# A change to a kernel

A Trainium2 kernel in raw Bass. Each change is traced through the code before it is run; then its result is given, and at the end why.

## The inputs

From the reference program:

~~~python
kernel_name = 'mk_conv_seq_d2_conv_nchw256_r2_7018dc'
~~~

The reference program's inputs, by name, type and shape:

~~~text
x: float32 [4, 128, 32, 32]
L0_conv_W_in1: float32 [512, 128]
L0_conv_conv_w1: float32 [256, 4]
L0_conv_conv_b1: float32 [256]
L0_conv_W_x1: float32 [40, 256]
L0_conv_W_dt1: float32 [256, 8]
L0_conv_b_dt1: float32 [256]
L0_conv_A_log1: float32 [256, 16]
L0_conv_D_skip1: float32 [256]
L0_conv_W_out1: float32 [128, 256]
L0_conv_W_in2: float32 [512, 128]
L0_conv_conv_w2: float32 [256, 4]
L0_conv_conv_b2: float32 [256]
L0_conv_W_x2: float32 [40, 256]
L0_conv_W_dt2: float32 [256, 8]
L0_conv_b_dt2: float32 [256]
L0_conv_A_log2: float32 [256, 16]
L0_conv_D_skip2: float32 [256]
L0_conv_W_out2: float32 [128, 256]
L1_conv_gamma0: float32 [128]
L1_conv_beta0: float32 [128]
L1_conv_w0: float32 [128, 128, 3, 3]
L1_conv_gamma1: float32 [128]
L1_conv_beta1: float32 [128]
L1_conv_w1: float32 [128, 128, 3, 3]
~~~

## The kernel

This version passes the check below. Parts that the changes do not touch are left out, as marked.

~~~python
from contextlib import ExitStack
import concourse.bass as bass
from concourse import mybir
ALU = mybir.AluOpType
ACT = mybir.ActivationFunctionType
AX = mybir.AxisListType
F32 = mybir.dt.float32
BF16 = mybir.dt.bfloat16
NB, C, H, W = 4, 128, 32, 32
HW = H * W
D = C
L = W
E_IN = 2 * D
HALVES = E_IN // 128
NST = 16
RANK = D // 16
VECTORS = 3
KCONV = 4
TOKENS = NB * HW
CHUNK = 512
CSEQ = CHUNK // L
BLOCKS = CHUNK // 128
MAMBAS = 2
CHUNKS_PER_IMAGE = HW // CHUNK
ITEMS_PER_IMAGE = CHUNKS_PER_IMAGE * MAMBAS
ITEMS = NB * ITEMS_PER_IMAGE
LAST = ITEMS * NST
BC = 2 * NST
PARTS = 3
LPAD = KCONV - 1
TAPS = 9
EPS = 1e-5
HP, WP = H + 2, W + 2
TILES = NB * 2
ROWS = H // 2
WCOUNT = C * C * TAPS
SLOTS = 8
PAIRS = 2
PRODUCTS = 2
FAR = 1e33
A_LEAST = 1e-30
TURNED = (2, 5, 8, 11, 14)
PLAIN = tuple(s for s in range(NST) if s not in TURNED)
POOL_C = (2, 3, 5, 8, 9, 11, 14, 15)
DVE_C = tuple(s for s in range(NST) if s not in POOL_C)
B_GROUPS = ((0, 1), (3, 4), (6, 7), (9, 10), (12, 13), (15,))
C_GROUPS = tuple((s, s + 1) for s in range(0, NST, 2))
PE_TAPS = {14: ((2, 0), (2, 1)), 15: ((2, 2), (2, 3)), 0: ((1, 4), (1, 5)), 1: ((1, 6),), 2: ((1, 7),)}
PE_SUMS = {0: (-3,), 1: (-2,), 2: (-1,), 3: (0,), 4: (1,), 5: (2,), 6: (3,), 7: (4,), 8: (5,), 9: (6,), 10: (7,),
           11: (8,), 12: (9,), 13: (10,), 14: (11,), 15: (12,)}
PE_OUT = {10: (0,), 11: (1, 2), 12: (3,)}
POOL_B = {0: (4,), 2: (6,), 3: (7,), 5: (9,), 6: (10,), 8: (12,), 9: (13,), 11: (15,), 13: (16,), 14: (17,), 15: (19,)}
ACT_TURNED = {0: (2,), 1: (5,), 7: (8,), 10: (11,), 13: (14,)}
ACT_PRODUCTS = {1: (5,), 2: (8,), 8: (11,), 10: (14,), 14: (18,)}
AT_POST = 3
AT_SILU = 3
AT_Z = 4
AT_DBC = 5
AT_DT = 6
AT_EXP = 7
AT_LOST = 8
AT_LN = 9
AT_ADD = 10
AT_U = 11
AT_TURN = (12, 13)
AT_OUT = 13
AT_KERNELS = (11, 12, 13)
AT_STATS = 8
def before(states, n):
    return n // NST * len(states) + sum(s < n % NST for s in states)
def mamba_conv_kernel(nc, t, out):
    x = t["x"]
    ctx = ExitStack()
    with ctx:
        def sb(name, shape, dt=F32):
            return ctx.enter_context(nc.sbuf_tensor(name, shape, dt))
        def sem(name):
            return ctx.enter_context(nc.semaphore(name))
        ident = sb("ident", [128, 128])
# ... lines 80 to 85 left out
        def staged(columns):
            raw_used[0] += columns
            assert raw_used[0] <= SLOTS * HALVES * CHUNK
            return raw[:, raw_used[0] - columns:raw_used[0]]
        XROWS = BC + RANK
# ... lines 91 to 99 left out
        w_x = [sb(f"w_x{m}", [128, HALVES, XROWS]) for m in range(2)]
# ... lines 101 to 106 left out
        a_neg = [sb(f"a_neg{m}", [128, HALVES, NST]) for m in range(2)]
# ... lines 108 to 124 left out
        X_IMAGE = (HW // L) * (LPAD + L)
        res = [x_flat[:, b * X_IMAGE:b * X_IMAGE + HW] for b in range(NB)]
        xc = [sb(f"xc{m}", [128, HALVES, CHUNK]) for m in range(2)]
        gate = [sb(f"gate{m}", [128, HALVES, CHUNK]) for m in range(2)]
        dt = [sb(f"dt{m}", [128, HALVES, CHUNK]) for m in range(2)]
        u = sb("u", [128, HALVES, CHUNK])
        u_tok = sb("u_tok", [128, BLOCKS, E_IN])
        b_tok = [sb(f"b_tok{m}", [128, BLOCKS, NST]) for m in range(2)]
        product = [sb(f"product{j}", [128, BLOCKS, E_IN]) for j in range(PRODUCTS)]
        dbc = sb("dbc", [XROWS, CHUNK])
        sp_e = sb("sp_e", [128, HALVES, CHUNK])
        sp_l = sb("sp_l", [128, HALVES, CHUNK])
        b_wide = sb("b_wide", [128, len(PLAIN), CHUNK])
        c_wide = sb("c_wide", [128, NST, CHUNK])
        c_flat = c_wide[:, :, :].rearrange("p s n -> p (s n)")
        PAD_WORDS = NB * HP * WP // 2
# ... lines 141 to 143 left out
        bc_rows = [nc.dram_tensor(f"bc_rows{j}", [BC, CHUNK], F32, kind="Internal").ap() for j in range(2)]
# ... lines 145 to 150 left out
        banks = ctx.enter_context(nc.psum_tensor("bank", [128, 8, CHUNK], F32))
        bank = [banks[:, i, :] for i in range(8)]
        pair = [banks[:, HALVES * j:HALVES * j + HALVES, :] for j in range(PAIRS)]
        y_sum = banks[:, 4:6, :]
        work = [bank[6], bank[7]]
# ... lines 156 to 176 left out
        taps_mm = sem("taps_mm")
        z_mm = sem("z_mm")
        dbc_mm = sem("dbc_mm")
        b_tok_mm = sem("b_tok_mm")
        dt_mm = sem("dt_mm")
        u_tok_mm = sem("u_tok_mm")
        xc_ready = sem("xc_ready")
        gate_ready = sem("gate_ready")
        dbc_ready = sem("dbc_ready")
        b_tok_ready = sem("b_tok_ready")
        abs_ready = sem("abs_ready")
        relu_ready = sem("relu_ready")
        exp_ready = sem("exp_ready")
# ... lines 190 to 193 left out
        dt_ready = sem("dt_ready")
        u_ready = sem("u_ready")
        dt_far = sem("dt_far")
        u_tok_ready = sem("u_tok_ready")
        product_ready = sem("product_ready")
        turned_input = sem("turned_input")
        turned_decay = sem("turned_decay")
        rows_stored = sem("rows_stored")
        b_loaded = [sem(f"b_loaded{q}") for q in range(len(B_GROUPS))]
        c_loaded = [sem(f"c_loaded{q}") for q in range(len(C_GROUPS))]
        plain_decay = sem("plain_decay")
        plain_input = sem("plain_input")
        scanned = sem("scanned")
        output_dve = sem("output_dve")
        output_pool = sem("output_pool")
# ... lines 209 to 227 left out
        def wait(eng, semaphore, count):
            if count > 0:
                eng.wait_ge(semaphore, count)
        def wait_output(eng, n):
            if n % NST in POOL_C:
                wait(eng, output_pool, before(POOL_C, n + 1))
            else:
                wait(eng, output_dve, before(DVE_C, n + 1))
        def wait_pair_free(eng, n):
            last = n - PAIRS
            if last < 0:
                return
            if last % NST in POOL_C:
                wait(eng, scanned, last + 1)
            else:
                wait(eng, output_dve, before(DVE_C, last + 1))
        def wait_slot_free(eng, n):
            wait(eng, summed, n - SLOTS + 1)
        def image_output(k):
            half = k % ITEMS_PER_IMAGE
            return half if k >= ITEMS_PER_IMAGE and half < 2 else None
        def outputs_before(k):
            return 2 * (k // ITEMS_PER_IMAGE - 1) + k % ITEMS_PER_IMAGE
        def inner(part, n):
            b, r = n // 2, ROWS * (n % 2)
            return pad[part][:, b, 1 + r:1 + r + ROWS, 1:1 + W]
        def tile(n):
            return state[:, n % SLOTS, :, :]
        def flat(halves):
            return halves.rearrange("p h n -> p (h n)")
        def over_halves(row):
            return row.unsqueeze(1).to_broadcast([128, HALVES, CHUNK])
        def res_half(n):
            return res[n // 2][:, n % 2 * CHUNK:(n % 2 + 1) * CHUNK]
        def load_x_tokens(eng, first, last):
            rows = x.rearrange("b c h w -> (b c h w)").rearrange("(a p d) -> p a d", p=128, d=D)
            a, b = first * CHUNK // 128, last * CHUNK // 128
            eng.dma_start(x_tok[:, a:b, :], rows[:, a:b, :]).then_inc(load_x, 16)
        def load_matrices(eng, m):
            s, w = str(m + 1), t[f"L0_conv_W_x{m + 1}"]
            eng.dma_start(w_in_raw[m][:, :, :],
                          t[f"L0_conv_W_in{s}"].rearrange("(a p) d -> p a d", p=128)).then_inc(load_w[m], 16)
            eng.dma_start(w_x_raw[m][0:BC, :], w[RANK:RANK + BC, :]).then_inc(load_w[m], 16)
            eng.dma_start(w_x_raw[m][BC:XROWS, :], w[0:RANK, :]).then_inc(load_w[m], 16)
            rows = t[f"L0_conv_W_out{s}"].rearrange("c (h i q) -> c i h q", h=HALVES, i=2)
            for i in range(2):
                eng.dma_start(w_out_raw[m][:, 128 * i:128 * i + 128].rearrange("c (h q) -> c h q", h=HALVES),
                              rows[:, i, :, :]).then_inc(load_w[m], 16)
# ... lines 276 to 287 left out
        W_LOADS = 16 * (1 + 2 + 2 + 1 + 1 + VECTORS + 1)
        K_LOADS = 16 * 2 * 3
# ... lines 290 to 301 left out
        def x_group(g):
            return ("x", g, [x_tok[:, 4 * g + a, :] for a in range(4)], 128, (0, 128),
                    x_t[:, g * CSEQ:(g + 1) * CSEQ, LPAD:])
        GROUPS = [*weight_groups(0), x_group(0)]
        FIRST = len(GROUPS)
        GROUPS += [*weight_groups(1), *(x_group(g) for g in range(1, TOKENS // CHUNK))]
        NG = len(GROUPS)
        assert FIRST % 2 == 0 and NG % 2 == 0 and NG - FIRST <= NST - 2
        X_LOADS = [1, 2] + [3] * (TOKENS // CHUNK - 2)
        QUARTERS = [(0, 0), (1, 1), (0, 1), (1, 0)]
        SETUP_BANKS = 3
        def setup_bank(g):
            return bank[3 + g % SETUP_BANKS]
        def setup_copy(eng, copy, g, done):
            what, _, sources, cols, (lo, hi), target = GROUPS[g]
            src = setup_bank(g)[lo:hi, 0:cols * len(sources)]
            if what == "x":
                src = src.rearrange("p (q l) -> p q l", l=L)
            if what == "z":
                src = src.rearrange("p (h i q) -> p h i q", h=HALVES, i=2)
            eng.wait_ge(setup_mm, g + 1)
            copy(target, src).then_inc(done, 1)
        @block.sync
        def _(sp):
# ... lines 326 to 329 left out
            for n in range(2):
                sp.dma_start(k_raw[n], t[f"L1_conv_w{n}"].rearrange("o i a b -> o (i a b)")).then_inc(load_k, 16)
                sp.dma_start(gamma[n][:, :], t[f"L1_conv_gamma{n}"].rearrange("(p a) -> p a", a=1)).then_inc(load_k, 16)
                sp.dma_start(beta[n][:, :], t[f"L1_conv_beta{n}"].rearrange("(p a) -> p a", a=1)).then_inc(load_k, 16)
            def store_rows(k):
                if k >= 2:
                    for q in range(len(B_GROUPS)):
                        sp.wait_ge(b_loaded[q], 16 * (k - 1))
                    for q in range(len(C_GROUPS)):
                        sp.wait_ge(c_loaded[q], 16 * (k - 1))
                sp.wait_ge(dbc_ready, k + 1)
                sp.dma_start(bc_rows[k % 2], dbc[0:BC, :]).then_inc(rows_stored, 16)
                sp.wait_ge(rows_stored, 16 * (k + 1))
            def spread(wide, first, k, row, count, loaded):
                sp.dma_start(wide[:, first:first + count, :].rearrange("p s n -> p (s n)"),
                             bc_rows[k % 2][row:row + count, :].rearrange("s n -> (s n)").unsqueeze(0)
                             .to_broadcast([128, count * CHUNK])).then_inc(loaded, 16)
            def spread_b(k, q):
                states = B_GROUPS[q]
                if k > 0:
                    sp.wait_ge(plain_input, before(PLAIN, NST * (k - 1) + states[-1] + 1))
                spread(b_wide, PLAIN.index(states[0]), k, states[0], len(states), b_loaded[q])
            def spread_c(k, q):
                if k > 0:
                    for s in C_GROUPS[q]:
                        wait_output(sp, NST * (k - 1) + s)
                spread(c_wide, C_GROUPS[q][0], k, NST + C_GROUPS[q][0], len(C_GROUPS[q]), c_loaded[q])
            for k in range(ITEMS):
                store_rows(k)
                spread_b(k, 0)
                spread_b(k, 1)
                spread_c(k, 0)
                spread_b(k, 2)
                spread_c(k, 1)
                spread_c(k, 2)
                spread_b(k, 3)
                spread_c(k, 3)
                spread_b(k, 4)
                spread_c(k, 4)
                spread_c(k, 5)
                spread_b(k, 5)
                spread_c(k, 6)
                spread_c(k, 7)
                if k % ITEMS_PER_IMAGE == ITEMS_PER_IMAGE - 1:
                    b = k // ITEMS_PER_IMAGE
                    sp.wait_ge(z_mm, 2 * (k + 1))
                    sp.dma_start(res[b], x[b].rearrange("c h w -> c (h w)")).then_inc(load_res[b], 16)
            for n in range(TILES):
                sp.wait_ge(y_ready, n + 1)
                b, half = n // 2, n % 2
                sp.dma_start(out[b].rearrange("c h w -> c (h w)")[:, half * CHUNK:(half + 1) * CHUNK],
                             res_half(n)).then_inc(y_stored, 16)
            sp.wait_ge(y_stored, 16 * TILES)
        @block.gpsimd
        def _(pool):
            for m in (ident, ident16):
                pool.memset(m[:, :], 0.0).then_inc(consts, 1)
            pool.wait_ge(consts, 2)
            for m in (ident, ident16):
                pool.affine_select(out=m[:, :], in_=m[:, :], compare_op=ALU.not_equal, fill=1.0, base=0,
                                   pattern=[[-1, 128]], channel_multiplier=1).then_inc(identities, 1)
            pool.memset(ones[:, :], 1.0).then_inc(consts, 1)
            pool.memset(ident2[:, :], 0.0).then_inc(consts, 1)
            for i in range(2):
                pool.wait_ge(consts, 4)
                if i > 0:
                    pool.wait_ge(twin_ready, i)
                pool.affine_select(out=ident2[:, :], in_=ident2[:, :], compare_op=ALU.not_equal, fill=1.0,
                                   base=-64 * i, pattern=[[-1, 64]], channel_multiplier=1).then_inc(twin_ready, 1)
            def times_b(n):
                if n >= LAST:
                    return
                k, s = n // NST, n % NST
                wait(pool, u_ready, k + 1)
                group = next(q for q in range(len(B_GROUPS)) if s in B_GROUPS[q])
                wait(pool, b_loaded[group], 16 * (k + 1))
                wait_slot_free(pool, n)
                pool.tensor_tensor(tile(n), u[:, :, :], over_halves(b_wide[:, PLAIN.index(s), :]),
                                   ALU.mult).then_inc(plain_input, 1)
            def times_c(n):
                if n < 0 or n % NST not in POOL_C:
                    return
                wait(pool, scanned, n + 1)
                wait(pool, c_loaded[n % NST // 2], 16 * (n // NST + 1))
                pool.tensor_tensor(tile(n), tile(n), over_halves(c_wide[:, n % NST, :]),
                                   ALU.mult).then_inc(output_pool, 1)
            def prepare(k, s):
                if k >= ITEMS:
                    return
                m = k % 2
                if s == AT_LOST:
                    wait(pool, lost_ready, k + 1)
                    wait(pool, relu_ready, 2 * k + 2)
                    pool.tensor_tensor(sp_l[:, :, :], dt[m][:, :, :], sp_l[:, :, :],
                                       ALU.subtract).then_inc(rest_ready, 1)
                if s == AT_U:
                    wait(pool, dt_ready, k + 1)
                    wait(pool, xc_ready, 2 * k + 2)
                    wait(pool, u_tok_mm, 2 * k)
                    wait(pool, plain_input, before(PLAIN, NST * k))
                    pool.tensor_tensor(u[:, :, :], dt[m][:, :, :], xc[m][:, :, :], ALU.mult).then_inc(u_ready, 1)
                    wait(pool, u_ready, k + 1)
                    pool.memset(dt[m][:, :, :].rearrange("p h (q l) -> p (h q) l", l=L)[:, :, 0:1],
                                FAR).then_inc(dt_far, 1)
            for k in range(-1, ITEMS):
                for s in range(NST):
                    n = NST * k + s
                    times_c(n - 1)
                    for b in POOL_B.get(s, ()):
                        if NST * k + b >= 0:
                            times_b(NST * k + b)
                    prepare(k + 1, s)
            times_c(LAST - 1)
            pool.wait_ge(output_pool, before(POOL_C, LAST))
            pool.wait_ge(output_dve, before(DVE_C, LAST))
            for part in range(PARTS):
                pool.memset(pad[part][:, :, 0:HP:HP - 1, :], 0.0).then_inc(pads_zero, 1)
                pool.memset(pad[part][:, :, 1:HP - 1, 0:WP:WP - 1], 0.0).then_inc(pads_zero, 1)
        @block.scalar
        def _(act):
            def copy(o, i_):
                return act.activation(o, i_, ACT.Copy)
            load_x_tokens(act, 0, 1)
            for m in range(2):
                load_vectors(act, m)
            def a_log(m):
                act.wait_ge(load_w[m], W_LOADS)
                act.activation(a_neg[m][:, :, :], a_neg[m][:, :, :], ACT.Exp).then_inc(a_exp, 1)
            def kernels(s):
                if s == AT_KERNELS[0] - 1:
                    act.wait_ge(load_k, K_LOADS)
                    for n in range(2):
                        act.activation(k_sign[n], k_raw[n], ACT.Sign).then_inc(k_signed, 1)
                if s in AT_KERNELS[:2]:
                    n = AT_KERNELS.index(s)
                    act.wait_ge(k_mm, n + 1)
                    copy(k_t[n][:, 0:8, :].rearrange("p a e -> p (a e)"), work[0].bitcast(BF16)).then_inc(k_copied, 1)
            def plain_decays(n):
                if n >= LAST or n % NST in TURNED:
                    return
                k, s = n // NST, n % NST
                wait(act, dt_far, k + 1)
                wait_pair_free(act, n)
                for h in range(HALVES):
                    act.activation(pair[n % PAIRS][:, h, :], dt[k % 2][:, h, :], ACT.Exp,
                                   scale=a_neg[k % 2][:, h, s:s + 1]).then_inc(plain_decay, 1)
            def turned_decays(n):
                if n >= LAST:
                    return
                k, s = n // NST, n % NST
                wait(act, dt_far, k + 1)
                wait_slot_free(act, n)
                for h in range(HALVES):
                    act.activation(tile(n)[:, h, :], dt[k % 2][:, h, :], ACT.Exp,
                                   scale=a_neg[k % 2][:, h, s:s + 1]).then_inc(turned_decay, 1)
            def products(n):
                if n >= LAST:
                    return
                k, s = n // NST, n % NST
                j = before(TURNED, n)
                wait(act, u_tok_ready, 2 * k + 2)
                wait(act, b_tok_ready, k + 1)
                wait(act, turned_input, j - PRODUCTS + 1)
                for blk in range(BLOCKS):
                    act.activation(product[j % PRODUCTS][:, blk, :], u_tok[:, blk, :], ACT.Identity,
                                   scale=b_tok[k % 2][:, blk, s:s + 1]).then_inc(product_ready, 1)
            def prepare(k, s):
                if k >= ITEMS:
                    return
                m = k % 2
                if s == AT_SILU:
                    wait(act, u_ready, k - 1)
                    for h in range(HALVES):
                        wait(act, taps_mm, 2 * k + h + 1)
                        act.activation(xc[m][:, h, :], work[h], ACT.Silu, bias=conv_b[m][:, h:h + 1]).then_inc(xc_ready, 1)
                if s == AT_Z:
                    wait(act, gated, k - 1)
                    for h in range(HALVES):
                        wait(act, z_mm, 2 * k + h + 1)
                        act.activation(gate[m][:, h, :], work[h], ACT.Silu).then_inc(gate_ready, 1)
                    act.preload_act_table_set("natural_log_exp_and_others")
                if s == AT_DBC:
                    wait(act, dbc_mm, k + 1)
                    wait(act, rows_stored, 16 * k)
                    copy(dbc[:, :], work[0][0:XROWS, :]).then_inc(dbc_ready, 1)
                    wait(act, b_tok_mm, k + 1)
                    wait(act, product_ready, BLOCKS * len(TURNED) * (k - 1))
                    copy(b_tok[m][:, :, :].rearrange("p a n -> p (a n)"),
                         work[1][:, 0:BLOCKS * NST]).then_inc(b_tok_ready, 1)
                if s == AT_DT:
                    wait(act, lost_ready, k)
                    wait(act, ln_ready, k)
                    wait(act, plain_decay, HALVES * len(PLAIN) * (k - 1))
                    wait(act, turned_decay, HALVES * len(TURNED) * (k - 1))
                    for h in range(HALVES):
                        wait(act, dt_mm, 2 * k + h + 1)
                        act.activation(sp_e[:, h, :], work[h], ACT.Abs, bias=b_dt[m][:, h:h + 1]).then_inc(abs_ready, 1)
                        act.activation(dt[m][:, h, :], work[h], ACT.Relu, bias=b_dt[m][:, h:h + 1]).then_inc(relu_ready, 1)
                if s == AT_EXP:
                    wait(act, abs_ready, 2 * k + 2)
                    act.activation(sp_e[:, :, :], sp_e[:, :, :], ACT.Exp, scale=-1.0).then_inc(exp_ready, 1)
                    wait(act, exp_ready, k + 1)
                    wait(act, relu_ready, 2 * k + 2)
                    act.activation(works, sp_e[:, :, :], ACT.Identity, bias=1.0).then_inc(one_ready, 1)
                if s == AT_LN:
                    wait(act, lost_ready, k + 1)
                    act.activation(works, sp_e[:, :, :], ACT.Ln, bias=1.0).then_inc(ln_ready, 1)
                if s in AT_TURN:
                    j = AT_TURN.index(s)
                    wait(act, u_tok_mm, 2 * k + j + 1)
                    wait(act, product_ready, BLOCKS * len(TURNED) * k)
                    copy(u_tok[:, 2 * j:2 * j + 2, :].rearrange("p a d -> p (a d)"), work[1]).then_inc(u_tok_ready, 1)
            a_log(0)
            for g in range(0, FIRST, 2):
                setup_copy(act, copy, g, setup_act)
            act.wait_ge(setup_dve, FIRST // 2)
            for k in range(-1, ITEMS):
                for s in range(NST):
# ... lines 548 to 553 left out
                        act.wait_ge(a_ready, 2)
                        act.wait_ge(setup_dve, NG // 2)
                    if n + 1 >= 0:
                        plain_decays(n + 1)
                    for e in ACT_TURNED.get(s, ()):
                        if k >= 0:
                            turned_decays(NST * k + e)
                    prepare(k + 1, s)
                    for e in ACT_PRODUCTS.get(s, ()):
                        if NST * k + e >= 0:
                            products(NST * k + e)
                    if k == 0:
                        kernels(s)
            for layer in range(2):
# ... lines 568 to 570 left out
                else:
                    act.activation(bn_tmp[:, 0:1], mv[:, 1:2], ACT.Sqrt, bias=eps[:, 0:1],
                                   scale=k_mean_sq[:, 0:1]).then_inc(bn_std, 1)
                act.wait_ge(bn_ready, layer + 1)
                def normalized(n, target, three_d):
                    src = res_half(n) if layer == 0 else bank[n][:, :]
                    if three_d:
                        src = src.rearrange("p (r w) -> p r w", w=W)
                    return act.activation(target, src, ACT.Relu, bias=bn_b[layer][:, 0:1],
                                          scale=bn_a[layer][:, 0:1])
                if layer == 0:
                    act.wait_ge(pads_zero, 2 * PARTS)
                for first in range(0, TILES, 2):
                    for n in (first, first + 1):
                        normalized(n, inner(0, n), True).then_inc(act_hi, 1)
                    for n in (first, first + 1):
                        g = TILES * layer + n
# ... lines 588 to 591 left out
        def _(dve):
# ... lines 593 to 596 left out
            def scale_taps(m):
                dve.wait_ge(load_w[m], W_LOADS)
                for h in range(HALVES):
                    dve.tensor_tensor(w_tap_raw[m][:, h, :, :],
                                      w_in_raw[m][:, h, :].unsqueeze(1).to_broadcast([128, KCONV, 128]),
                                      conv_w[m][:, h, :].unsqueeze(2).to_broadcast([128, KCONV, 128]),
                                      ALU.mult).then_inc(taps_ready, 1)
            def negate(m):
                dve.wait_ge(a_exp, m + 1)
                dve.tensor_scalar(a_neg[m][:, :, :], a_neg[m][:, :, :], A_LEAST, -1.0, ALU.max,
                                  ALU.mult).then_inc(a_ready, 1)
            scale_taps(0)
            negate(0)
# ... lines 610 to 612 left out
            def kernels(s):
                if s == AT_KERNELS[0]:
                    dve.wait_ge(load_k, K_LOADS)
                if s in AT_KERNELS[:2]:
                    n = AT_KERNELS.index(s)
                    dve.tensor_reduce(k_abs[:, n:n + 1], k_raw[n], AX.X, ALU.add,
                                      apply_absolute_value=True).then_inc(k_summed, 1)
                if s == AT_KERNELS[2]:
                    dve.wait_ge(k_mm, 3)
                    for n in range(2):
                        dve.tensor_copy(k_t[n][:, 8, :],
                                        work[0][:, 64 * n:64 * n + 64].bitcast(BF16)).then_inc(k_copied, 1)
                    dve.tensor_scalar(k_mean[:, :], work[0][:, 256:258], 1.0 / WCOUNT, None,
                                      ALU.mult).then_inc(k_mean_ready, 1)
                    dve.wait_ge(k_mean_ready, 1)
                    dve.tensor_tensor(k_mean_sq[:, :], k_mean[:, :], k_mean[:, :], ALU.mult).then_inc(k_mean_ready, 1)
            def scan(n):
                s = n % NST
                if s in TURNED:
                    wait(dve, turned_decay, HALVES * before(TURNED, n + 1))
                    wait(dve, turned_input, before(TURNED, n + 1))
                    decay, source = tile(n), pair[n % PAIRS]
                else:
                    wait(dve, plain_input, before(PLAIN, n + 1))
                    wait(dve, plain_decay, HALVES * before(PLAIN, n + 1))
                    decay, source = pair[n % PAIRS], tile(n)
                target = tile(n) if s in POOL_C else pair[n % PAIRS]
                dve.tensor_tensor_scan(flat(target), flat(decay), flat(source), 0.0,
                                       ALU.mult, ALU.add).then_inc(scanned, 1)
            def times_c(n):
                k, s = n // NST, n % NST
                if s in POOL_C:
                    return
                wait(dve, c_loaded[s // 2], 16 * (k + 1))
                wait(dve, scanned, n + 1)
                dve.tensor_tensor(tile(n), pair[n % PAIRS], over_halves(c_wide[:, s, :]),
                                  ALU.mult).then_inc(output_dve, 1)
            def prepare(k, s):
                if k >= ITEMS:
                    return
                m = k % 2
                if s == AT_LOST:
                    wait(dve, one_ready, k + 1)
                    wait(dve, dt_ready, k)
                    dve.scalar_tensor_tensor(sp_l[:, :, :], works, 1.0, sp_e[:, :, :],
                                             ALU.subtract, ALU.subtract).then_inc(lost_ready, 1)
                if s == AT_ADD:
                    wait(dve, ln_ready, k + 1)
                    wait(dve, rest_ready, k + 1)
                    dve.tensor_tensor(dt[m][:, :, :], works, sp_l[:, :, :], ALU.add).then_inc(dt_ready, 1)
            def post(k):
                m, j, b = k % 2, k // 2 % 2, k // ITEMS_PER_IMAGE
                wait(dve, summed, NST * (k + 1))
                wait(dve, gate_ready, 2 * k + 2)
                if b >= 2:
                    wait(dve, out_mm, 2 * (b - 1))
                dve.tensor_tensor(y_gated[b % 2][:, 2 * m:2 * m + 2, j * CHUNK:(j + 1) * CHUNK], y_sum,
                                  gate[m][:, :, :], ALU.mult).then_inc(gated, 1)
            def skip_diagonal(m):
                dve.wait_ge(twin_ready, 2)
                dve.wait_ge(setup_dve, (5 + FIRST * m) // 2 + 1)
                for h in range(HALVES):
                    dve.tensor_scalar(d_diag[m][:, h, :], ident2[:, :], d_skip[m][:, h:h + 1], None,
                                      ALU.mult).then_inc(diag_ready, 1)
            def add_output(b, part, bank_):
                wait(dve, out_mm, 2 * b + part + 1)
                if part == 0:
                    dve.wait_ge(load_res[b], 16)
                dst = res_half(2 * b + part)
                dve.tensor_tensor(dst, dst, bank_, ALU.add).then_inc(res_added, 1)
            def statistics(layer, n):
                if layer == 0:
                    dve.wait_ge(res_added, n // 2 * 2 + 2)
                    src = res_half(n)
                else:
                    dve.wait_ge(conv_mm, n + 1)
                    src = bank[n][:, :]
                dve.bn_stats(stats[:, n, :], src).then_inc(stat_done, 1)
# ... lines 691 to 755 left out
        def _(pe):
# ... lines 757 to 771 left out
            def kernels(s):
                if s == AT_KERNELS[0]:
                    pe.wait_ge(dt_ready, 2)
                    pe.wait_ge(k_signed, 2)
                if s in AT_KERNELS[1:]:
                    pe.wait_ge(k_copied, s - AT_KERNELS[0])
                if s in AT_KERNELS[:2]:
                    taps = k_sign[AT_KERNELS.index(s)].rearrange("p (i q) -> p q i", q=TAPS)
                    for q in range(8):
                        mm = pe.transpose(work[0][:, 64 * q:64 * q + 64].bitcast(BF16), taps[:, q, :], ident16[:, :])
                    mm.then_inc(k_mm, 1)
                if s == AT_KERNELS[2]:
                    for n in range(2):
                        taps = k_sign[n].rearrange("p (i q) -> p q i", q=TAPS)
                        pe.transpose(work[0][:, 64 * n:64 * n + 64].bitcast(BF16), taps[:, 8, :], ident16[:, :])
                    pe.wait_ge(k_summed, 2)
                    pe.matmul(work[0][:, 256:258], ones[:, :], k_abs[:, :]).then_inc(k_mm, 1)
            def by_sequence(psum):
                return psum.rearrange("p (q l) -> p q l", l=L)
            def chunk_of(k, first):
                return x_t[:, k // 2 * CSEQ:(k // 2 + 1) * CSEQ, first:first + L]
            def project(k, part):
# ... lines 794 to 800 left out
                    if k == 2:
                        pe.wait_ge(k_copied, 4)
                        pe.wait_ge(k_mean_ready, 1)
                if part == KCONV:
                    wait(pe, u_tok_ready, 2 * k)
                mm = pe.matmul(by_sequence(work[h]), w_tap[k % 2][:, h, tap, :], chunk_of(k, tap),
                               start=(tap == 0), stop=(tap == KCONV - 1))
                if tap == KCONV - 1:
                    mm.then_inc(taps_mm, 1)
            def turn_input(n):
                if n % NST not in TURNED:
                    return
                j = before(TURNED, n)
                wait(pe, product_ready, BLOCKS * (j + 1))
                wait_pair_free(pe, n)
                for blk in range(BLOCKS):
                    for h in range(HALVES):
                        mm = pe.transpose(pair[n % PAIRS][:, h, 128 * blk:128 * blk + 128],
                                          product[j % PRODUCTS][:, blk, 128 * h:128 * h + 128], ident[:, :])
                mm.then_inc(turned_input, 1)
            def sum_quarter(b, h, weights, source, first, last):
                rows = slice(64 * b, 64 * b + 64)
                return pe.matmul(y_sum[64 * h:64 * h + 64, b, :], weights[rows, :], source[rows, h, :],
                                 start=first, stop=last)
            def sum_states(n):
                if n < 0:
                    return
                k, m = n // NST, n // NST % 2
                if n % NST == 0:
                    wait(pe, gated, k)
                    wait(pe, xc_ready, 2 * k + 2)
                    if k < 2:
                        pe.wait_ge(diag_ready, HALVES * (m + 1))
                    for b, h in QUARTERS:
                        sum_quarter(b, h, d_diag[m][:, h, :], xc[m], True, False)
                wait_output(pe, n)
                for b, h in QUARTERS:
                    mm = sum_quarter(b, h, ident2[:, :], tile(n), False, n % NST == NST - 1)
                mm.then_inc(summed, 1)
            def prepare(k, s):
                if k >= ITEMS:
                    return
                m = k % 2
                if s == AT_Z:
                    for h in range(HALVES):
                        wait(pe, xc_ready, 2 * k + h + 1)
                        pe.matmul(by_sequence(work[h]), w_z[m][:, h, :], chunk_of(k, LPAD)).then_inc(z_mm, 1)
                if s == AT_DBC:
                    wait(pe, gate_ready, 2 * k + 1)
                    for h in range(HALVES):
                        mm = pe.matmul(work[0][0:XROWS, :], w_x[m][:, h, :], xc[m][:, h, :],
                                       start=(h == 0), stop=(h == HALVES - 1))
                    mm.then_inc(dbc_mm, 1)
                    wait(pe, gate_ready, 2 * k + 2)
                    for blk in range(BLOCKS):
                        for h in range(HALVES):
                            mm = pe.matmul(work[1][:, NST * blk:NST * blk + NST], xc[m][:, h, 128 * blk:128 * blk + 128],
                                           w_x[m][:, h, 0:NST], start=(h == 0), stop=(h == HALVES - 1),
                                           skip_group_check=True)
                    mm.then_inc(b_tok_mm, 1)
                if s == AT_DT:
                    wait(pe, dbc_ready, k + 1)
                    for h in range(HALVES):
                        if h == 1:
                            wait(pe, b_tok_ready, k + 1)
                        pe.matmul(work[h], w_dt[m][BC:, 128 * h:128 * h + 128], dbc[BC:, :]).then_inc(dt_mm, 1)
                if s in AT_TURN:
                    j = AT_TURN.index(s)
                    if j == 0:
                        wait(pe, u_ready, k + 1)
                    else:
                        wait(pe, u_tok_ready, 2 * k + 1)
                    for i in range(2):
                        for h in range(HALVES):
                            mm = pe.transpose(work[1][:, E_IN * i + 128 * h:E_IN * i + 128 * h + 128],
                                              u[:, h, 128 * (2 * j + i):128 * (2 * j + i) + 128], ident[:, :])
                    mm.then_inc(u_tok_mm, 1)
            def project_out(b, r, place):
                q = r % 4
                wait(pe, gated, ITEMS_PER_IMAGE * (b + 1))
                for g in range(4):
                    mm = pe.matmul(place[:, 128 * q:128 * q + 128],
                                   y_gated[b % 2][:, g, r:HW:8], w_out[g // 2][:, g % 2, :],
                                   start=(g == 0), stop=(g == 3), skip_group_check=True)
                if q == 3:
                    mm.then_inc(out_mm, 1)
            pe.wait_ge(identities, 2)
            pe.wait_ge(zeros, 3)
# ... lines 889 to 894 left out
            for k in range(-1, ITEMS):
                for s in range(NST):
# ... lines 897 to 901 left out
                        pe.wait_ge(consts, 4)
                        pe.wait_ge(setup_act, NG // 2)
                        pe.wait_ge(setup_dve, NG // 2)
                    if k >= 0 and n + 1 < LAST:
                        turn_input(n + 1)
                    for j in PE_SUMS.get(s, ()):
                        sum_states(NST * k + j)
                    prepare(k + 1, s)
# ... lines 910 to 923 left out
            for layer in range(2):
                for n in range(TILES):
                    b, r = n // 2, ROWS * (n % 2)
                    for part in range(PARTS):
                        if n % 2 == 0:
                            pe.wait_ge((act_hi, act_mid, act_lo)[part], TILES * layer + n + 2)
                            if layer == 1 and part == 0:
                                pe.wait_ge(act_full, TILES + n + 2)
# ... lines 932 to 936 left out
_INS = ['x'] + [f'L0_conv_{n}{m}' for m in (1, 2) for n in
                ('W_in', 'conv_w', 'conv_b', 'W_x', 'W_dt', 'b_dt', 'A_log', 'D_skip', 'W_out')] + \
       [f'L1_conv_{n}' for n in ('gamma0', 'beta0', 'w0', 'gamma1', 'beta1', 'w1')]
def kernel(**inputs):
# ... lines 941 to 946 left out
    for name in _INS:
        a = _np.ascontiguousarray(inputs[name])
        arrays[f"in_{name}_dram"] = a
        tensors[name] = nc.dram_tensor(f"in_{name}_dram", a.shape, _mybir.dt.from_np(a.dtype),
                                       kind="ExternalInput").ap()
    out = nc.dram_tensor("out_0_dram", (NB, C, H, W), F32, kind="ExternalOutput").ap()
# ... lines 953 to 956 left out
~~~

## The check

Each version is built for the chip and then run in the instruction-level simulator with its race detector on. The run must end, and the outputs must be finite and agree with the reference within bounds. A version can fail by a data race, a semaphore race, a deadlock, NaN or inf, wrong values, a read of memory that it has not written, or a refusal by the build. The simulator fills memory that was never written with NaN and refuses most reads of bytes that still belong to an earlier tile. The race detector takes semaphore waits and drains, with what follows from them, as order. Queue order serves between TensorE's matmuls and transposes, except in the row-tile case below; on another engine it does not order a compute instruction's write after an earlier compute instruction's read, whatever the distance. It also counts as data races, when nothing orders them, two engines on one PSUM bank and 32-partition quadrant, reads included; two matmuls from different row tiles of one tiling mode into one bank and quadrant; and two Pool instructions in which different Q7 cores both read or both write the same 16 partitions, the cores being counted from each operand's start partition. A wait on an engine's compute instruction covers its earlier compute instructions. Most reads of SBUF or PSUM bytes last written under another tensor's name are refused, padding included.

## Change 1, to the kernel above

~~~diff
--- before.py
+++ after.py
@@ -19,7 +19,6 @@
 TOKENS = NB * HW
 CHUNK = 512
 CSEQ = CHUNK // L
-BLOCKS = CHUNK // 128
 MAMBAS = 2
 CHUNKS_PER_IMAGE = HW // CHUNK
 ITEMS_PER_IMAGE = CHUNKS_PER_IMAGE * MAMBAS
@@ -36,22 +35,17 @@
 WCOUNT = C * C * TAPS
 SLOTS = 8
 PAIRS = 2
-PRODUCTS = 2
 FAR = 1e33
 A_LEAST = 1e-30
-TURNED = (2, 5, 8, 11, 14)
-PLAIN = tuple(s for s in range(NST) if s not in TURNED)
-POOL_C = (2, 3, 5, 8, 9, 11, 14, 15)
+POOL_C = (2, 5, 9, 12, 15)
 DVE_C = tuple(s for s in range(NST) if s not in POOL_C)
-B_GROUPS = ((0, 1), (3, 4), (6, 7), (9, 10), (12, 13), (15,))
+B_GROUPS = tuple(tuple(range(s, s + 4)) for s in range(0, NST, 4))
 C_GROUPS = tuple((s, s + 1) for s in range(0, NST, 2))
 PE_TAPS = {14: ((2, 0), (2, 1)), 15: ((2, 2), (2, 3)), 0: ((1, 4), (1, 5)), 1: ((1, 6),), 2: ((1, 7),)}
 PE_SUMS = {0: (-3,), 1: (-2,), 2: (-1,), 3: (0,), 4: (1,), 5: (2,), 6: (3,), 7: (4,), 8: (5,), 9: (6,), 10: (7,),
            11: (8,), 12: (9,), 13: (10,), 14: (11,), 15: (12,)}
 PE_OUT = {10: (0,), 11: (1, 2), 12: (3,)}
-POOL_B = {0: (4,), 2: (6,), 3: (7,), 5: (9,), 6: (10,), 8: (12,), 9: (13,), 11: (15,), 13: (16,), 14: (17,), 15: (19,)}
-ACT_TURNED = {0: (2,), 1: (5,), 7: (8,), 10: (11,), 13: (14,)}
-ACT_PRODUCTS = {1: (5,), 2: (8,), 8: (11,), 10: (14,), 14: (18,)}
+POOL_LEAD = 3
 AT_POST = 3
 AT_SILU = 3
 AT_Z = 4
@@ -62,7 +56,6 @@
 AT_LN = 9
 AT_ADD = 10
 AT_U = 11
-AT_TURN = (12, 13)
 AT_OUT = 13
 AT_KERNELS = (11, 12, 13)
 AT_STATS = 8
@@ -128,13 +121,10 @@
         gate = [sb(f"gate{m}", [128, HALVES, CHUNK]) for m in range(2)]
         dt = [sb(f"dt{m}", [128, HALVES, CHUNK]) for m in range(2)]
         u = sb("u", [128, HALVES, CHUNK])
-        u_tok = sb("u_tok", [128, BLOCKS, E_IN])
-        b_tok = [sb(f"b_tok{m}", [128, BLOCKS, NST]) for m in range(2)]
-        product = [sb(f"product{j}", [128, BLOCKS, E_IN]) for j in range(PRODUCTS)]
         dbc = sb("dbc", [XROWS, CHUNK])
         sp_e = sb("sp_e", [128, HALVES, CHUNK])
         sp_l = sb("sp_l", [128, HALVES, CHUNK])
-        b_wide = sb("b_wide", [128, len(PLAIN), CHUNK])
+        b_wide = sb("b_wide", [128, NST, CHUNK])
         c_wide = sb("c_wide", [128, NST, CHUNK])
         c_flat = c_wide[:, :, :].rearrange("p s n -> p (s n)")
         PAD_WORDS = NB * HP * WP // 2
@@ -177,13 +167,10 @@
         taps_mm = sem("taps_mm")
         z_mm = sem("z_mm")
         dbc_mm = sem("dbc_mm")
-        b_tok_mm = sem("b_tok_mm")
         dt_mm = sem("dt_mm")
-        u_tok_mm = sem("u_tok_mm")
         xc_ready = sem("xc_ready")
         gate_ready = sem("gate_ready")
         dbc_ready = sem("dbc_ready")
-        b_tok_ready = sem("b_tok_ready")
         abs_ready = sem("abs_ready")
         relu_ready = sem("relu_ready")
         exp_ready = sem("exp_ready")
@@ -194,15 +181,11 @@
         dt_ready = sem("dt_ready")
         u_ready = sem("u_ready")
         dt_far = sem("dt_far")
-        u_tok_ready = sem("u_tok_ready")
-        product_ready = sem("product_ready")
-        turned_input = sem("turned_input")
-        turned_decay = sem("turned_decay")
         rows_stored = sem("rows_stored")
         b_loaded = [sem(f"b_loaded{q}") for q in range(len(B_GROUPS))]
         c_loaded = [sem(f"c_loaded{q}") for q in range(len(C_GROUPS))]
-        plain_decay = sem("plain_decay")
-        plain_input = sem("plain_input")
+        decay_ready = sem("decay_ready")
+        input_ready = sem("input_ready")
         scanned = sem("scanned")
         output_dve = sem("output_dve")
         output_pool = sem("output_pool")
@@ -347,8 +330,8 @@
             def spread_b(k, q):
                 states = B_GROUPS[q]
                 if k > 0:
-                    sp.wait_ge(plain_input, before(PLAIN, NST * (k - 1) + states[-1] + 1))
-                spread(b_wide, PLAIN.index(states[0]), k, states[0], len(states), b_loaded[q])
+                    sp.wait_ge(input_ready, NST * (k - 1) + states[-1] + 1)
+                spread(b_wide, states[0], k, states[0], len(states), b_loaded[q])
             def spread_c(k, q):
                 if k > 0:
                     for s in C_GROUPS[q]:
@@ -359,15 +342,13 @@
                 spread_b(k, 0)
                 spread_b(k, 1)
                 spread_c(k, 0)
+                spread_c(k, 1)
                 spread_b(k, 2)
-                spread_c(k, 1)
                 spread_c(k, 2)
+                spread_c(k, 3)
                 spread_b(k, 3)
-                spread_c(k, 3)
-                spread_b(k, 4)
                 spread_c(k, 4)
                 spread_c(k, 5)
-                spread_b(k, 5)
                 spread_c(k, 6)
                 spread_c(k, 7)
                 if k % ITEMS_PER_IMAGE == ITEMS_PER_IMAGE - 1:
@@ -401,11 +382,10 @@
                     return
                 k, s = n // NST, n % NST
                 wait(pool, u_ready, k + 1)
-                group = next(q for q in range(len(B_GROUPS)) if s in B_GROUPS[q])
-                wait(pool, b_loaded[group], 16 * (k + 1))
+                wait(pool, b_loaded[s // 4], 16 * (k + 1))
                 wait_slot_free(pool, n)
-                pool.tensor_tensor(tile(n), u[:, :, :], over_halves(b_wide[:, PLAIN.index(s), :]),
-                                   ALU.mult).then_inc(plain_input, 1)
+                pool.tensor_tensor(tile(n), u[:, :, :], over_halves(b_wide[:, s, :]),
+                                   ALU.mult).then_inc(input_ready, 1)
             def times_c(n):
                 if n < 0 or n % NST not in POOL_C:
                     return
@@ -425,8 +405,7 @@
                 if s == AT_U:
                     wait(pool, dt_ready, k + 1)
                     wait(pool, xc_ready, 2 * k + 2)
-                    wait(pool, u_tok_mm, 2 * k)
-                    wait(pool, plain_input, before(PLAIN, NST * k))
+                    wait(pool, input_ready, NST * k)
                     pool.tensor_tensor(u[:, :, :], dt[m][:, :, :], xc[m][:, :, :], ALU.mult).then_inc(u_ready, 1)
                     wait(pool, u_ready, k + 1)
                     pool.memset(dt[m][:, :, :].rearrange("p h (q l) -> p (h q) l", l=L)[:, :, 0:1],
@@ -434,10 +413,9 @@
             for k in range(-1, ITEMS):
                 for s in range(NST):
                     n = NST * k + s
+                    if n + POOL_LEAD >= 0:
+                        times_b(n + POOL_LEAD)
                     times_c(n - 1)
-                    for b in POOL_B.get(s, ()):
-                        if NST * k + b >= 0:
-                            times_b(NST * k + b)
                     prepare(k + 1, s)
             times_c(LAST - 1)
             pool.wait_ge(output_pool, before(POOL_C, LAST))
@@ -464,35 +442,15 @@
                     n = AT_KERNELS.index(s)
                     act.wait_ge(k_mm, n + 1)
                     copy(k_t[n][:, 0:8, :].rearrange("p a e -> p (a e)"), work[0].bitcast(BF16)).then_inc(k_copied, 1)
-            def plain_decays(n):
-                if n >= LAST or n % NST in TURNED:
+            def decay_readys(n):
+                if n >= LAST:
                     return
                 k, s = n // NST, n % NST
                 wait(act, dt_far, k + 1)
                 wait_pair_free(act, n)
                 for h in range(HALVES):
                     act.activation(pair[n % PAIRS][:, h, :], dt[k % 2][:, h, :], ACT.Exp,
-                                   scale=a_neg[k % 2][:, h, s:s + 1]).then_inc(plain_decay, 1)
-            def turned_decays(n):
-                if n >= LAST:
-                    return
-                k, s = n // NST, n % NST
-                wait(act, dt_far, k + 1)
-                wait_slot_free(act, n)
-                for h in range(HALVES):
-                    act.activation(tile(n)[:, h, :], dt[k % 2][:, h, :], ACT.Exp,
-                                   scale=a_neg[k % 2][:, h, s:s + 1]).then_inc(turned_decay, 1)
-            def products(n):
-                if n >= LAST:
-                    return
-                k, s = n // NST, n % NST
-                j = before(TURNED, n)
-                wait(act, u_tok_ready, 2 * k + 2)
-                wait(act, b_tok_ready, k + 1)
-                wait(act, turned_input, j - PRODUCTS + 1)
-                for blk in range(BLOCKS):
-                    act.activation(product[j % PRODUCTS][:, blk, :], u_tok[:, blk, :], ACT.Identity,
-                                   scale=b_tok[k % 2][:, blk, s:s + 1]).then_inc(product_ready, 1)
+                                   scale=a_neg[k % 2][:, h, s:s + 1]).then_inc(decay_ready, 1)
             def prepare(k, s):
                 if k >= ITEMS:
                     return
@@ -512,15 +470,10 @@
                     wait(act, dbc_mm, k + 1)
                     wait(act, rows_stored, 16 * k)
                     copy(dbc[:, :], work[0][0:XROWS, :]).then_inc(dbc_ready, 1)
-                    wait(act, b_tok_mm, k + 1)
-                    wait(act, product_ready, BLOCKS * len(TURNED) * (k - 1))
-                    copy(b_tok[m][:, :, :].rearrange("p a n -> p (a n)"),
-                         work[1][:, 0:BLOCKS * NST]).then_inc(b_tok_ready, 1)
                 if s == AT_DT:
                     wait(act, lost_ready, k)
                     wait(act, ln_ready, k)
-                    wait(act, plain_decay, HALVES * len(PLAIN) * (k - 1))
-                    wait(act, turned_decay, HALVES * len(TURNED) * (k - 1))
+                    wait(act, decay_ready, HALVES * NST * (k - 1))
                     for h in range(HALVES):
                         wait(act, dt_mm, 2 * k + h + 1)
                         act.activation(sp_e[:, h, :], work[h], ACT.Abs, bias=b_dt[m][:, h:h + 1]).then_inc(abs_ready, 1)
@@ -534,11 +487,6 @@
                 if s == AT_LN:
                     wait(act, lost_ready, k + 1)
                     act.activation(works, sp_e[:, :, :], ACT.Ln, bias=1.0).then_inc(ln_ready, 1)
-                if s in AT_TURN:
-                    j = AT_TURN.index(s)
-                    wait(act, u_tok_mm, 2 * k + j + 1)
-                    wait(act, product_ready, BLOCKS * len(TURNED) * k)
-                    copy(u_tok[:, 2 * j:2 * j + 2, :].rearrange("p a d -> p (a d)"), work[1]).then_inc(u_tok_ready, 1)
             a_log(0)
             for g in range(0, FIRST, 2):
                 setup_copy(act, copy, g, setup_act)
@@ -554,14 +502,8 @@
                         act.wait_ge(a_ready, 2)
                         act.wait_ge(setup_dve, NG // 2)
                     if n + 1 >= 0:
-                        plain_decays(n + 1)
-                    for e in ACT_TURNED.get(s, ()):
-                        if k >= 0:
-                            turned_decays(NST * k + e)
+                        decay_readys(n + 1)
                     prepare(k + 1, s)
-                    for e in ACT_PRODUCTS.get(s, ()):
-                        if NST * k + e >= 0:
-                            products(NST * k + e)
                     if k == 0:
                         kernels(s)
             for layer in range(2):
@@ -627,17 +569,10 @@
                     dve.wait_ge(k_mean_ready, 1)
                     dve.tensor_tensor(k_mean_sq[:, :], k_mean[:, :], k_mean[:, :], ALU.mult).then_inc(k_mean_ready, 1)
             def scan(n):
-                s = n % NST
-                if s in TURNED:
-                    wait(dve, turned_decay, HALVES * before(TURNED, n + 1))
-                    wait(dve, turned_input, before(TURNED, n + 1))
-                    decay, source = tile(n), pair[n % PAIRS]
-                else:
-                    wait(dve, plain_input, before(PLAIN, n + 1))
-                    wait(dve, plain_decay, HALVES * before(PLAIN, n + 1))
-                    decay, source = pair[n % PAIRS], tile(n)
-                target = tile(n) if s in POOL_C else pair[n % PAIRS]
-                dve.tensor_tensor_scan(flat(target), flat(decay), flat(source), 0.0,
+                wait(dve, input_ready, n + 1)
+                wait(dve, decay_ready, HALVES * (n + 1))
+                target = tile(n) if n % NST in POOL_C else pair[n % PAIRS]
+                dve.tensor_tensor_scan(flat(target), flat(pair[n % PAIRS]), flat(tile(n)), 0.0,
                                        ALU.mult, ALU.add).then_inc(scanned, 1)
             def times_c(n):
                 k, s = n // NST, n % NST
@@ -801,23 +736,10 @@
                     if k == 2:
                         pe.wait_ge(k_copied, 4)
                         pe.wait_ge(k_mean_ready, 1)
-                if part == KCONV:
-                    wait(pe, u_tok_ready, 2 * k)
                 mm = pe.matmul(by_sequence(work[h]), w_tap[k % 2][:, h, tap, :], chunk_of(k, tap),
                                start=(tap == 0), stop=(tap == KCONV - 1))
                 if tap == KCONV - 1:
                     mm.then_inc(taps_mm, 1)
-            def turn_input(n):
-                if n % NST not in TURNED:
-                    return
-                j = before(TURNED, n)
-                wait(pe, product_ready, BLOCKS * (j + 1))
-                wait_pair_free(pe, n)
-                for blk in range(BLOCKS):
-                    for h in range(HALVES):
-                        mm = pe.transpose(pair[n % PAIRS][:, h, 128 * blk:128 * blk + 128],
-                                          product[j % PRODUCTS][:, blk, 128 * h:128 * h + 128], ident[:, :])
-                mm.then_inc(turned_input, 1)
             def sum_quarter(b, h, weights, source, first, last):
                 rows = slice(64 * b, 64 * b + 64)
                 return pe.matmul(y_sum[64 * h:64 * h + 64, b, :], weights[rows, :], source[rows, h, :],
@@ -851,30 +773,12 @@
                         mm = pe.matmul(work[0][0:XROWS, :], w_x[m][:, h, :], xc[m][:, h, :],
                                        start=(h == 0), stop=(h == HALVES - 1))
                     mm.then_inc(dbc_mm, 1)
-                    wait(pe, gate_ready, 2 * k + 2)
-                    for blk in range(BLOCKS):
-                        for h in range(HALVES):
-                            mm = pe.matmul(work[1][:, NST * blk:NST * blk + NST], xc[m][:, h, 128 * blk:128 * blk + 128],
-                                           w_x[m][:, h, 0:NST], start=(h == 0), stop=(h == HALVES - 1),
-                                           skip_group_check=True)
-                    mm.then_inc(b_tok_mm, 1)
                 if s == AT_DT:
                     wait(pe, dbc_ready, k + 1)
                     for h in range(HALVES):
                         if h == 1:
-                            wait(pe, b_tok_ready, k + 1)
+                            wait(pe, gate_ready, 2 * k + 2)
                         pe.matmul(work[h], w_dt[m][BC:, 128 * h:128 * h + 128], dbc[BC:, :]).then_inc(dt_mm, 1)
-                if s in AT_TURN:
-                    j = AT_TURN.index(s)
-                    if j == 0:
-                        wait(pe, u_ready, k + 1)
-                    else:
-                        wait(pe, u_tok_ready, 2 * k + 1)
-                    for i in range(2):
-                        for h in range(HALVES):
-                            mm = pe.transpose(work[1][:, E_IN * i + 128 * h:E_IN * i + 128 * h + 128],
-                                              u[:, h, 128 * (2 * j + i):128 * (2 * j + i) + 128], ident[:, :])
-                    mm.then_inc(u_tok_mm, 1)
             def project_out(b, r, place):
                 q = r % 4
                 wait(pe, gated, ITEMS_PER_IMAGE * (b + 1))
@@ -902,8 +806,6 @@
                         pe.wait_ge(consts, 4)
                         pe.wait_ge(setup_act, NG // 2)
                         pe.wait_ge(setup_dve, NG // 2)
-                    if k >= 0 and n + 1 < LAST:
-                        turn_input(n + 1)
                     for j in PE_SUMS.get(s, ()):
                         sum_states(NST * k + j)
                     prepare(k + 1, s)
~~~

### Trace

1. Hunks in order.
   - Constants: `BLOCKS`, `PRODUCTS`, `TURNED`, `PLAIN`, `POOL_B`, `ACT_TURNED`, `ACT_PRODUCTS` and `AT_TURN` go. `POOL_C` becomes (2, 5, 9, 12, 15), `B_GROUPS` becomes four groups of four, and `POOL_LEAD = 3` is new. `AT_U = 11` stays.
   - SBUF: `u_tok`, `b_tok` and `product` go; `b_wide` gets 16 states.
   - Semaphores: the turned ones go; `decay_ready` and `input_ready` replace the plain ones.
   - SP: `spread_b` indexes by state and waits on `input_ready`; four B spreads are interleaved with eight C spreads.
   - Pool: `times_b` covers every state, issued at n + 3 before `times_c(n - 1)`. The `AT_U` wait becomes `input_ready`, `NST * k`.
   - ACT: decays for every state go into `pair`; the turned decays, products, b_tok copy and u_tok copies go.
   - DVE: `scan` always takes decay from `pair` and source from `tile`.
   - PE: `turn_input`, the b_tok matmuls and the u transposes go, with the `u_tok_ready` wait in `project`. `AT_DT` h = 1 waits for `gate_ready` 2k+2.

2. Space, per partition: `b_wide` grows by 5 × 2048 = 10240 bytes. Removed are `u_tok` 4096, `b_tok` 2 × 256 and `product` 2 × 4096, together 12800. The total shrinks, so space is no concern.

3. SP and `b_wide`. Does group indexing agree on both sides? The groups are (0..3), (4..7), (8..11), (12..15); Pool waits `b_loaded[s // 4]` for 16(k+1), one DMA per item and group. `spread(b_wide, states[0], k, states[0], len(states), ...)` writes those same rows. The overwrite for item k waits `input_ready` at 16(k-1) + last + 1, which covers the last reader. `store_rows` iterates over `len(B_GROUPS)`, now 4. The indices agree.

4. DVE scan and `pair`. State n = 0: ACT writes pair 0 with two increments and the scan waits `decay_ready` 2 and `input_ready` 1. State 0 is in DVE_C, so the scan writes pair 0 in place, `times_c` waits `scanned` 1 and writes tile 0. ACT for n = 2 waits `output_dve` for 1. For n = 4 the previous user is 2, in POOL_C, whose scan wrote the tile; `scanned` 3 suffices. Bank sharing of ACT and DVE is ordered by `wait(eng, scanned, last + 1)` or the `output_dve` wait.

5. PE, `work[1]` at `AT_DT`. The previous reader is the second gate Silu, whose increment makes `gate_ready` 2k+2, exactly the new wait. `work[0]` is covered by `dbc_ready` k+1. The `dbc` rewrite waits `rows_stored` 16k and `dbc_mm` k+1; PE issued the previous `dt_mm` matmuls before that one, and a wait covers earlier ones.

6. PE `project`. The u transposes at steps 12 and 13 had waited `u_ready` and so, through Pool, `dt_ready`. Does `project` at part 0 still order its write of work[0] after the DVE read at `AT_ADD`? The deciding lines of `project` are partly left out, so this stays open and is not used.

7. Pool slot reuse. `times_b(n + 3)` waits `summed` for n + 3 - 8 + 1 = n - 4, so sums up to n - 5. Those need `times_c(n - 5)`, issued by Pool in iteration n - 4. PE's `PE_SUMS` issues state n - 3 at step n for all n. There is no circular wait here.

8. Pool `AT_U`. Can its wait be met by what Pool has already issued? The lines are `wait(pool, input_ready, NST * k)` in `prepare`, called as `prepare(k + 1, s)`, and the only increment of `input_ready` is in Pool's own `times_b`.
   - Block k = -1: n runs -16 to -1. `n + POOL_LEAD >= 0` holds from n = -3 (s = 13): `times_b(0)`, then 1 and 2 at s = 14 and 15. `prepare(0, 11)` at s = 11 waits for 0, which `wait` skips, so `u_ready` reaches 1 and `times_b(0)` can go ahead. Three have been issued at the end of the block.
   - Block k = 0: s = 0 issues `times_b(3)`, s = 1 issues 4, and so on to s = 11, which issues `times_b(14)`. Issued so far: states 0 to 14, fifteen increments.
   - Then `times_c(10)`, which is not in `POOL_C`, does nothing.
   - Then `prepare(1, 11)`: `wait(pool, input_ready, NST * 1)` asks for 16. The sixteenth increment belongs to `times_b(15)`, which stands at s = 12, behind this wait on the same queue.

9. Is the count off by a mistake in the order? In the passing code, step 11 issues `POOL_B[11] = (15,)` before `prepare`. Plain states issued by then are 0, 1 and 3 from block -1, and 4, 6, 7, 9, 10, 12, 13, 15 from block 0. That is 11, and `before(PLAIN, 16)` is 11, so that wait closes. With lead 3 at step 11 the new schedule reaches only state 14. `AT_U` is an unchanged context line at 11, and `prepare` comes after `times_b` in the iteration. The arithmetic stands: 15 against 16.

10. Can anyone else release Pool? `input_ready` is a fresh semaphore, and SP and DVE only wait on it. The semaphore stays at 15 for ever. DVE's `scan(15)` waits `input_ready` 16, and item 1 never gets its `u_ready` 2. Hence `dt_far` stays at 1, ACT stops at `wait(act, dt_far, 2)` for n = 16, and the sums at state 15 stop too. The stop holds on every schedule.

11. Earlier faults before that point? Tile slots 0 to 2 are written in block -1 while setup staging shares sized space through `raw`; slot 0 was already written at step 13, but `weight_groups` is partly left out, so slot 2 is not judged. Pool's u multiply reads dt after `dt_ready` and the memset waits `u_ready`. No printed line shows a race in these.

12. Weighing. The certain fault is Pool waiting in block 0, step 11 for an increment it issues itself at step 12. The unseen ordering in `project` or in the staging is only possible. The forecast is a hang with `input_ready` at 15, Pool waiting for 16.

Verdict before the run: it deadlocks (chance of passing: 3 in 100).

### Result

The version deadlocked.

~~~text
DeadlockException: Deadlock detected!
simulate(): machine quiescent with 42 timeline(s) still parked — deadlock:
  core 0 I-107: parked on SemWait { wait: SyncWait { sync_type: semaphore, id: 155, ant_name: Some("input_ready"), wait_mode: sem_ge_imm, wait_value: Some(16), wait_reg: None }, receive_overhead_ns: 0 }
  core 0 I-2399: parked on SemWait { wait: SyncWait { sync_type: semaphore, id: 140, ant_name: Some("dt_far"), wait_mode: sem_ge_imm, wait_value: Some(2), wait_reg: None }, receive_overhead_ns: 4 }
  core 0 I-3976: parked on SemWait { wait: SyncWait { sync_type: semaphore, id: 155, ant_name: Some("input_ready"), wait_mode: sem_ge_imm, wait_value: Some(16), wait_reg: None }, receive_overhead_ns: 11 }
  core 0 I-5815: parked on SemWait { wait: SyncWait { sync_type: semaphore, id: 158, ant_name: Some("output_pool"), wait_mode: sem_ge_imm, wait_value: Some(4), wait_reg: None }, receive_overhead_ns: 29 }
[cut]
~~~

## Trying a fix

Step 8 found it: Pool's unmet `input_ready` 16. Three numbers follow: `dt_far` 2 is ACT's, the larger-numbered `input_ready` 16 likely DVE's, and `output_pool` 4 PE's for state 12. The message is cut. Moving `AT_U` behind `times_b(15)` keeps the new `POOL_LEAD`.

~~~diff
--- before.py
+++ after.py
@@ -56,5 +56,5 @@
 AT_LN = 9
 AT_ADD = 10
-AT_U = 11
+AT_U = 12
 AT_OUT = 13
 AT_KERNELS = (11, 12, 13)
~~~

At step 12 Pool issues `times_b(15)` before `prepare`, so sixteen inputs per item exist; state 16 follows at step 13, and `dt_far` precedes ACT's need at step 15. No buffer or count grows. The remaining risk is an ordering the hang may have hidden: the left-out start of `project`. It shows no fault in print, so a pass is likely. Chance of passing: 80 in 100.

The patched version passed the check.

The run confirms that `AT_U = 12` cures the self-wait: state 15 is issued before the wait for sixteen inputs, with no wait dropped (the patched version was not run on a chip). The lead stays 3; Pool issues the next item's `u` one step later than with `AT_U = 11`. By the same count, a lead of 4 with `AT_U = 11` would also meet this wait. The message names no engine and is cut. SP's `spread_b(1, 3)` waits for `input_ready` 16 as well, so the message does not settle to which of Pool, SP and DVE its two `input_ready` lines belong. The staging risk and the start of `project` rested on left-out lines; the check raised nothing there.

## Why change 1 failed

The deciding rule is in the code: a queue cannot pass a wait that only an increment standing later on that same queue can meet. The original was protected by `11: (15,)` in `POOL_B`, issued before `prepare` in the same step. A chip would stall too, since no other engine increments this semaphore (not run).

The trace in hindsight. The forecast of a hang was right, by the right cause. Steps 8 and 9 decided it: 15 increments against 16, compared with 11 against 11 in the original; both recount correctly.

Step 10 is false in where PE stops: "the sums at state 15 stop too". The sums stop already at state 12, which needs `times_c(12)`, due at Pool's step 13, behind the wait.

Steps 6 and 11 rested partly on left-out lines (`project`, `weight_groups`). The patched version keeps those lines and passes, so the checker finds no race there; that says nothing about a chip.

To carry over. When a per-state issue table is replaced by a uniform lead, count the increments issued on the queue before each wait that the same engine must meet itself. Here the lead plus the step of `AT_U` must equal the item's last state, 15. Less leaves this wait short; more puts `times_b(16)`, which waits for the next item's `u_ready`, before the multiply that raises it.
